# A change to a kernel

A Trainium2 kernel in raw Bass. Each change is traced through the code before it is run; then its result is given, and at the end why.

## The inputs

The reference program's inputs, by name, type and shape:

~~~text
x: float32 [1250, 512]
src: int32 [20000]
dst: int32 [20000]
edge_attr_4: float32 [20000, 4]
edge_attr_8: float32 [20000, 8]
L0_gnn_Wq: float32 [512, 512]
L0_gnn_Wk: float32 [512, 512]
L0_gnn_Wv: float32 [512, 512]
L0_gnn_Wo: float32 [512, 512]
L0_gnn_ln1_g: float32 [512]
L0_gnn_ln1_b: float32 [512]
L0_gnn_ln2_g: float32 [512]
L0_gnn_ln2_b: float32 [512]
L0_gnn_W1: float32 [512, 256]
L0_gnn_b1: float32 [256]
L0_gnn_W2: float32 [256, 512]
L0_gnn_b2: float32 [512]
L0_ffn_gate_w: float32 [8, 512]
L0_ffn_gate_b: float32 [8]
L0_ffn_w1: float32 [8, 512, 2048]
L0_ffn_b1: float32 [8, 2048]
L0_ffn_w2: float32 [8, 2048, 512]
L0_ffn_b2: float32 [8, 512]
L1_gnn_W_up0: float32 [128, 128]
L1_gnn_W_up1: float32 [128, 128]
L1_gnn_W_mlp1: float32 [8, 64]
L1_gnn_W_mlp2: float32 [64, 64]
L1_gnn_W_mlp3: float32 [64, 64]
L1_gnn_W_mlp4: float32 [64, 512]
L1_gnn_W_out0: float32 [256, 128]
L1_gnn_W_out1: float32 [256, 128]
L1_ffn_Wr_sp: float32 [512, 8]
L1_ffn_br_sp: float32 [8]
L1_ffn_Wr_fq: float32 [512, 8]
L1_ffn_br_fq: float32 [8]
L1_ffn_Ws1: float32 [512, 256]
L1_ffn_bs1: float32 [256]
L1_ffn_Ws2: float32 [256, 512]
L1_ffn_bs2: float32 [512]
L1_ffn_W1_sp: float32 [8, 512, 256]
L1_ffn_b1_sp: float32 [8, 256]
L1_ffn_W2_sp: float32 [8, 256, 512]
L1_ffn_b2_sp: float32 [8, 512]
L1_ffn_W1_fq: float32 [8, 512, 256]
L1_ffn_b1_fq: float32 [8, 256]
L1_ffn_W2_fq: float32 [8, 256, 512]
L1_ffn_b2_fq: float32 [8, 512]
~~~

## The kernel

This version passes the check below. Parts that the changes do not touch are left out, as marked.

~~~python
import math
from contextlib import ExitStack
import concourse.bass as bass
from concourse import mybir
F32 = mybir.dt.float32
F16 = mybir.dt.float16
F32R = mybir.dt.float32r
I32 = mybir.dt.int32
U32 = mybir.dt.uint32
ALU = mybir.AluOpType
ACT = mybir.ActivationFunctionType
X_AXIS = mybir.AxisListType.X
NODES, DIM, EDGES = 1250, 512, 20000
P = 125
TILES = NODES // P
KC = DIM // 128
HEADS, DK = 8, 64
LANES, EPP = 128, 2
HALFB, BLOCKS, REGIONS, REGION, CRING = 64, 2 * TILES, 4, 1024, 8
EMAIN = EDGES // LANES
ETAIL = EDGES - EMAIN * LANES
ECOLS = EMAIN + 1
FILLS = 4
BATCH = 16
GROUP = LANES * EPP
GROUPS = (EDGES + BLOCKS * (GROUP - 1)) // GROUP
GROUPS += GROUPS % 2
ETILES = GROUPS * EPP
SLOTS = ETILES * LANES
QUADS = -(-GROUPS // 4)
EHID = 64
ECHUNKS = -(-ETILES // 8)
REC = 16
EPS = 1e-5
CHUNKS = [(0, 512), (512, 512), (1024, NODES - 1024)]
# ... lines 36 to 41 stand in the diff
FF1 = 256
TT1 = (NODES + EXPERTS * (LANES - 1)) // LANES
TT1 += TT1 % 2
ROWS1 = TT1 * LANES
BANKS = ("sp", "fq")
SILU_2MOM = 1.679177
MUL = 128
class Chain:
    def __init__(self, engine, done):
        self.engine, self.done, self.n = engine, done, 0
    def __call__(self, instruction):
        instruction.then_inc(self.done, 1)
        self.n += 1
        self.engine.wait_ge(self.done, self.n)
def gnn_moe_gnn_moe(nc, I, out):
    top = ExitStack()
    used = {}
    def fresh(name):
        used[name] = used.get(name, 0) + 1
        return name if used[name] == 1 else f"{name}_{used[name]}"
    def tile_in(stack):
        return lambda name, shape, dt=F32: stack.enter_context(nc.sbuf_tensor(fresh(name), shape, dt))
    def bank_in(stack):
        return lambda name, shape, dt=F32: stack.enter_context(nc.psum_tensor(fresh(name), shape, dt))
    finished = []
    def sems_in(stack):
        def allocate(*names):
            handles = [nc.alloc_semaphore(name=fresh(n)) for n in names]
            stack.callback(finished.extend, handles)
            return handles
        return allocate
# ... lines 73 to 84 left out
    xin0 = dram("xin0", (EXPERTS * ROWS0 + 2 * NODES, DIM))
# ... lines 86 to 88 left out
    with top:
        sb = tile_in(top)
        X = sb("X", [P, TILES, DIM])
        FT = sb("FT", [128, KC, NODES])
        ident = sb("ident", [128, 128])
        ones = sb("ones", [128, 128])
        before = sb("before", [128, 128])
        earlier = sb("earlier", [128, 128])
        zeros = sb("zeros", [128, DIM])
# ... lines 98 to 102 left out
        def front(KT, V):
            with ExitStack() as st:
# ... lines 105 to 111 left out
                stats_done, root_done, applied, turned, turned_moved = sems_in(st)(
# ... lines 113 to 121 left out
                ge, oh, cum, again = (sb("ge", [LANES, BLOCKS + 1, ECOLS], F16), sb("oh", [LANES, BLOCKS, ECOLS], F16),
                                      sb("cum", [LANES, BLOCKS, ECOLS], F16), sb("again", [LANES, BLOCKS, ECOLS], F16))
                tmp = sb("tmp", [LANES, BLOCKS, ECOLS])
                rows, base, grp = sb("rows", [LANES, BLOCKS]), sb("base", [LANES, BLOCKS]), sb("grp", [LANES, BLOCKS])
# ... lines 126 to 133 left out
                W = [sb(f"Wqkv{i}", [128, KC, DIM]) for i in range(3)]
# ... lines 135 to 143 left out
                with nc.Block() as block:
# ... lines 145 to 171 left out
                    def _(pool):
# ... lines 173 to 185 left out
                        nc.gpsimd.affine_select(out=before[:], in_=before[:], compare_op=ALU.is_ge, fill=1.0,
                                                base=0, pattern=[[-1, 128]], channel_multiplier=1)
                        nc.gpsimd.affine_select(out=ident[:], in_=ident[:], compare_op=ALU.not_equal, fill=1.0,
                                                base=0, pattern=[[-1, 128]], channel_multiplier=1)
                        nc.gpsimd.affine_select(out=earlier[:], in_=earlier[:], compare_op=ALU.is_ge, fill=1.0,
                                                base=0, pattern=[[1, 128]], channel_multiplier=-1).then_inc(consts, 1)
# ... lines 192 to 347 left out
        def layer_norm(src, dst, gain=None, shift=None, add_to=None, turned_to=None, chunks=None, pool_work=None):
# ... lines 349 to 400 left out
        def turning(stack, src, dst, chunks, ready=None):
            chunks = chunks or [lambda t, k=k: src[:, t, 128 * k:128 * (k + 1)] for k in range(KC)]
            ps = bank_in(stack)("ps", [128, 4, 512])
            turned, moved = sems_in(stack)("turned", "moved")
# ... lines 405 to 547 left out
                S = sb("S", [P, 2, NODES])
# ... lines 549 to 626 left out
                        def step(r, par, h, earlier, after):
                            i = 2 * r + par
                            n = HEADS * i + h
                            if after >= 2:
                                pe.wait_ge(masked, n + 2)
                                ahead = (HEADS * par + h + 2) // HEADS
                                scores(ahead % 2, (h + 2) % HEADS, r + 1 + ahead // 2)
                            if earlier >= 2:
                                if h % 2 == 0:
                                    pe.wait_ge(copied, 2 * n)
                                if h == 2:
                                    pe.wait_ge(normed, i + 1)
                                values(par if h >= 2 else 1 - par, (h // 2 - 1) % PAIRS, h % 2)
                                if h == 1:
                                    spread_inverse(1 - par, i)
                            if after >= 1:
                                pe.wait_ge(copied, 2 * (n + 1))
                                pe.wait_ge(probs_ready, n + 2)
                                turn((h + 1) % HEADS)
# ... lines 646 to 688 left out
                        def step(r, par, h, earlier, after):
                            i = 2 * r + par
                            n = HEADS * i + h
                            if after >= 2:
                                dve.wait_ge(turned, 2 * (n + 1))
                                ahead = (HEADS * par + h + 2) // HEADS
                                mask(n + 2, ahead % 2, (h + 2) % HEADS, r + 1 + ahead // 2)
                            if h == 1 and earlier >= 2:
                                normalise(i - 1, 1 - par)
                            if after >= 1:
                                if earlier >= 3:
                                    dve.wait_ge(valued, pairs_before(r, par, h))
                                copy(n + 1, h + 1)
                            if h == 3 and i + 1 < TILES:
                                deepen(i + 1)
                            if h == HEADS - 1:
                                dve.wait_ge(probs_ready, n + 1)
                                nc.vector.reciprocal(rz[:], z[:, par, :]).then_inc(inverse, 1)
                                nc.vector.tensor_scalar(has[:], mx[:, par, h:h + 1], 1e20, None, ALU.is_lt).then_inc(inverse, 1)
                                dve.wait_ge(inverse, 3 * i + 2)
                                nc.vector.tensor_scalar(rz_wide[:], rz[:].unsqueeze(2).to_broadcast([P, HEADS, DK]),
                                                        has[:], None, ALU.mult).then_inc(inverse, 1)
# ... lines 711 to 733 left out
                        def step(r, par, h, earlier, after):
                            n = 2 * HEADS * r + HEADS * par + h
                            if h == 1 and earlier >= 2:
                                lift(2 * r + par - 1, 1 - par)
                            if after >= 2:
                                ahead = (HEADS * par + h + 2) // HEADS
                                exp(n + 2, ahead % 2, (h + 2) % HEADS)
                            if after >= 1:
                                if earlier >= 3:
                                    act.wait_ge(valued, pairs_before(r, par, h))
                                copy(n + 1, h + 1)
# ... lines 745 to 1016 left out
        def node_major_product(srcT, weights, k_chunks, dst, bias=None, add=None, pool_work=None):
            with ExitStack() as st:
                sb, pb = tile_in(st), bank_in(st)
                loaded, done, moved = sems_in(st)("w_loaded", "product_done", "product_moved")
                W = sb("Wnm", [128, k_chunks, DIM])
# ... lines 1022 to 1054 left out
        def feature_major_layer(srcT, weights, bias, dstT, m_chunks, function, sync_work=None, pool_work=None):
            with ExitStack() as st:
                sb, pb = tile_in(st), bank_in(st)
                loaded, turned, bias_ready, done, moved = sems_in(st)(
                    "w_loaded", "bias_turned", "bias_ready", "product_done", "product_moved")
                W = sb("Wfm", [128, KC, m_chunks * 128])
# ... lines 1061 to 1094 left out
        def gate(srcT, weights, weights_are_rows, bias, probs, best, bestI):
# ... lines 1096 to 1098 left out
            with ExitStack() as st:
                sb, pb = tile_in(st), bank_in(st)
                loaded, turned, w_ready, done, logits_in, exped, steps = sems_in(st)(
                    "w_loaded", "w_turned", "w_ready", "logits_done", "logits_in", "exped", "gate_steps")
                W = sb("Wg", [128, KC, per_tile])
# ... lines 1104 to 1108 left out
                with nc.Block() as block:
                    @block.sync
                    def _(sp):
                        for s in range(sets):
                            own = slice(EXPERTS * s, EXPERTS * (s + 1))
                            if weights_are_rows:
                                sp.dma_start(Wraw[:], weights[s]).then_inc(loaded, 16)
                            else:
                                sp.dma_start(W[:, :, own], weights[s].rearrange("(k p) n -> p k n", p=128)).then_inc(loaded, 16)
                            sp.dma_start(biasB[:, own], row(bias[s]).broadcast_to([P, EXPERTS])).then_inc(loaded, 16)
                    @block.tensor
                    def _(pe):
                        pe.wait_ge(loaded, 32 * sets)
                        if weights_are_rows:
# ... lines 1123 to 1125 left out
                            last.then_inc(turned, 1)
# ... lines 1127 to 1133 left out
                    def _(act):
                        if weights_are_rows:
                            act.wait_ge(turned, 1)
                            nc.scalar.activation(W[:], ps[:, 1, 0:KC * EXPERTS].rearrange("p (k e) -> p k e", k=KC),
                                                 ACT.Copy).then_inc(w_ready, 1)
# ... lines 1139 to 1141 left out
                    def _(dve):
                        step = Chain(dve, steps)
                        dve.wait_ge(loaded, 32 * sets)
                        dve.wait_ge(done, 1)
                        step(nc.vector.tensor_tensor(lg[:].rearrange("p (t s) e -> p t (s e)", s=sets),
                                                     ps[:P, 0, 0:TILES * per_tile].rearrange("p (t e) -> p t e", t=TILES),
                                                     biasB[:].unsqueeze(1).to_broadcast([P, TILES, per_tile]), ALU.add))
                        step(nc.vector.tensor_reduce(mx[:], lg[:], X_AXIS, ALU.max))
                        nc.vector.tensor_tensor(lg[:], lg[:], mx[:].unsqueeze(2).to_broadcast(wide),
                                                ALU.subtract).then_inc(logits_in, 1)
                        dve.wait_ge(exped, 1)
                        step(nc.vector.tensor_reduce(zs[:], probs[:], X_AXIS, ALU.add))
                        step(nc.vector.reciprocal(zs[:], zs[:]))
                        step(nc.vector.tensor_tensor(probs[:], probs[:], zs[:].unsqueeze(2).to_broadcast(wide), ALU.mult))
                        for n in range(n_rows):
                            best_of = nc.vector.max(best[:, n, :], probs[:, n, :])
                        step(best_of)
                        for n in range(n_rows):
                            index_of = nc.vector.max_index(bestI[:, n, :], best[:, n, :], probs[:, n, :])
                        step(index_of)
# ... lines 1162 to 1168 stand in the diff
                nc.gpsimd.memset(W2b[:], 0.0)
                nc.gpsimd.memset(W3b[:], 0.0).then_inc(blank, 1)
# ... lines 1171 to 1189 stand in the diff
                r, rest = divmod(step, 8)
                stage, x = divmod(rest, 2)
                batch = 2 * r + x
                cols = 64 * min(8, ETILES - 8 * batch)
                return r, stage, x, batch, cols
            def on_pe(pe, step):
                r, stage, x, batch, cols = where(step)
                if batch >= ECHUNKS:
                    return
                if step == 0:
                    pe.wait_ge(loaded, all_loaded)
# ... lines 1201 to 1212 stand in the diff
                r, stage, x, batch, cols = where(step)
                if batch >= ECHUNKS:
# ... lines 1215 to 1221 stand in the diff
                    dst = (h1[:, x, 0:cols], h2[:, x, 0:cols], h3[:, batch % 4, 0:cols])[stage - 1]
                    nc.scalar.activation(dst, banks[x][:, 0:cols], ACT.Silu, scale=scales[stage - 1]).then_inc(out[x], 1)
            def store(sp, batch):
                cols = 64 * min(8, ETILES - 8 * batch)
                sp.wait_ge(out[batch % 2], 4 * (batch // 2) + 4)
                sp.dma_start(h3_dram[:, 512 * batch:512 * batch + cols], h3[:, batch % 4, 0:cols]).then_inc(stored[batch % 4], 16)
            def all_stored(sp):
# ... lines 1229 to 1279 stand in the diff
                            step(nc.vector.tensor_tensor(oh[:, c], e8, idxF[:, :, c:c + 1].to_broadcast(wide), ALU.is_equal))
                        step(nc.vector.tensor_tensor(routed[:], oh[:, 0], oh[:, 1], ALU.add))
                        step(nc.vector.tensor_scalar(routed[:], routed[:], -1.0, None, ALU.add))
                        step(nc.vector.tensor_tensor(w8[:], oh[:, 0], best[:, :, 0:1].to_broadcast(wide), ALU.mult))
                        step(nc.vector.tensor_tensor(tmp[:], oh[:, 1], best[:, :, 1:2].to_broadcast(wide), ALU.mult))
# ... lines 1285 to 1327 stand in the diff
                            nc.tensor.transpose(ps[:EXPERTS, 0, 128 * t:128 * t + P], w8[:, t, :], ident[:P, :P])
                        for c in range(2):
                            if c == 1:
                                pe.wait_ge(first_out, 1)
# ... lines 1332 to 1370 stand in the diff
            for r in starts:
                m = min(128, target.shape[0] - r)
                sp.dma_start(target[r:r + m, :], zeros[:m, :]).then_inc(zeroed, 16)
            return 16 * len(starts)
        def row_scatter(stack, src, slots, choices, target):
            (sent,) = sems_in(stack)("rows_sent")
            def program(pool):
                for t in range(TILES):
                    for c in range(choices):
                        pool.indirect_dma_start(
                            out=target, out_offset=bass.IndirectOffsetOnAxis(ap=slots[:, t, c:c + 1], axis=0),
                            in_=src[:, t, :], in_offset=None).then_inc(sent, 16)
                pool.wait_ge(sent, 16 * TILES * choices)
            return program
# ... lines 1385 to 1395 stand in the diff
                x_loaded = sems_in(st)("x_loaded0", "x_loaded1")
# ... lines 1397 to 1409 stand in the diff
                flat = FT[:].rearrange("p k n -> p (k n)")
                xT, yT = (flat[:, KC * ROWS0 * i:KC * ROWS0 * (i + 1)].rearrange("p (k n) -> p k n", k=KC) for i in range(2))
                hid = sb("hid", [128, MC0, ROWS0])
                hid_ps, y_ps, turn_ps = pb("hid_ps", [128, 4, 512]), pb("y_ps", [128, 2, 512]), pb("turn_ps", [128, 2, 512])
                with nc.Block() as block:
                    def load_rows(sp, e, b):
                        rows = xin0[bass.ds(e * ROWS0, ROWS0), :].rearrange("(c p) d -> p c d", p=HALF0)
                        sp.dma_start(xe[b][:], rows).then_inc(x_loaded[b], 16)
                    def load_first(sp, e, b):
                        sp.dma_start(W1[b][:], I["L0_ffn_w1"][bass.ds(e, 1)].rearrange("a (k p) n -> p (a k) n", p=128)
                                     ).then_inc(w1_loaded[b], 16)
                    def load_second(sp, e, b):
                        sp.dma_start(W2[b][:], I["L0_ffn_w2"][bass.ds(e, 1)].rearrange("a (m p) n -> p (a m) n", p=128)
# ... lines 1423 to 1430 stand in the diff
                        load_second(sp, 1, 1)
                        with sp.Fori(0, EXPERTS // 2 - 1) as r:
                            for b in range(2):
                                sp.wait_ge(hid_done, MC0 * (2 * r + b + 1))
                                sp.sem_inc(tick, 1)
                                load_rows(sp, 2 * r + 2 + b, b)
                                load_first(sp, 2 * r + 2 + b, b)
                                sp.wait_ge(y_done, KC * (2 * r + b + 1))
                                sp.sem_inc(tick, 1)
                                load_second(sp, 2 * r + 2 + b, b)
                    @block.gpsimd
                    def _(pool):
                        with pool.Fori(0, EXPERTS // 2) as r:
                            for b in range(2):
                                pool.wait_ge(back_moved, 2 * (2 * r + b + 1) + 2)
                                pool.sem_inc(tick, 1)
                                rows = yout0[bass.ds((2 * r + b) * ROWS0, ROWS0), :].rearrange("(c p) d -> p c d", p=HALF0)
                                pool.dma_start(rows, ye[b][:]).then_inc(stored[b], 16)
                                pool.wait_ge(stored[b], 16 * (r + 1))
                                pool.sem_inc(y_free, 1)
                    @block.tensor
                    def _(pe):
                        pe.wait_ge(b_loaded, 32)
                        nc.tensor.transpose(y_ps[:, 0, 0:EXPERTS * MC0], b1raw[:], ident[:])
                        nc.tensor.transpose(y_ps[:, 1, 0:EXPERTS * KC], b2raw[:], ident[:EXPERTS * KC, :EXPERTS * KC]
                                            ).then_inc(b_turned, 1)
                        pe.wait_ge(b_ready, 2)
                        pe.sem_inc(back_moved, 2)
                        def turn(r, b):
                            e = 2 * r + b
                            pe.wait_ge(x_loaded[b], 16 * (r + 1))
                            for c in range(2):
# ... lines 1463 to 1467 left out
                                last.then_inc(x_turned, 1)
                        def back(e, x_tiles):
                            pe.wait_ge(y_moved, KC * (e + 1))
                            pe.wait_ge(x_moved, x_tiles)
                            for c in range(2):
# ... lines 1473 to 1475 left out
                                last.then_inc(back_done, 1)
                        def expert(r, b, is_first, is_last):
                            e = 2 * r + b
                            pe.wait_ge(w1_loaded[b], 16 * (r + 1))
                            pe.wait_ge(x_moved, 2 * (e + 1))
                            for m in range(MC0):
                                if m == 2 and not is_first:
                                    back(e - 1, 2 * (e + 1))
                                if m >= 4:
                                    pe.wait_ge(hid_moved, MC0 * e + m - 3)
# ... lines 1486 to 1488 left out
                                last.then_inc(hid_done, 1)
                            if not is_last:
                                turn(r + b, 1 - b)
                            pe.wait_ge(w2_loaded[b], 16 * (r + 1))
# ... lines 1493 to 1512 left out
                    def _(act):
# ... lines 1514 to 1517 left out
                        def rows_in(e):
# ... lines 1519 to 1548 left out
        def combine(picks, result=None):
            with ExitStack() as st:
                sb = tile_in(st)
                RING = 4
# ... lines 1553 to 1556 left out
                with nc.Block() as block:
# ... lines 1558 to 1565 left out
                    def _(pool):
                        for n, (t, source, slots, _) in enumerate(jobs):
                            if n >= RING:
                                pool.wait_ge(added, n - RING + 1)
                            pool.indirect_dma_start(
                                out=got[:, n % RING, :], out_offset=None, in_=source,
                                in_offset=bass.IndirectOffsetOnAxis(ap=slots(t), axis=0)).then_inc(arrived[n % RING], 16)
# ... lines 1573 to 1580 left out
        def mix_up(xT):
            with ExitStack() as st:
                sb, pb = tile_in(st), bank_in(st)
                loaded, done, moved, stored = sems_in(st)("w_loaded", "mixed", "mixed_moved", "mixed_stored")
                W = sb("Wup", [128, 2, MUL])
                rows = sb("rows", [P, TILES, DIM])
# ... lines 1587 to 1612 left out
        def messages(MSG):
            BATCH = 8
            FULL, REST = ETILES // BATCH, ETILES % BATCH
            OHY = 4
            with ExitStack() as st:
                sb, pb = tile_in(st), bank_in(st)
                RECS = sb("RECS", [128, ETILES, REC])
# ... lines 1620 to 1631 left out
                rows = sb("rows", [128, BATCH, DIM])
                lane = sb("lane", [128, HALFB])
                oh, ohy = sb("oh", [128, 2, BATCH, HALFB]), sb("ohy", [128, OHY, 4, HALFB])
# ... lines 1635 to 1845 left out
        def place_nodes(chosen, slots, expertI, sync_work=None):
            with ExitStack() as st:
                sb, pb = tile_in(st), bank_in(st)
                steps, oh_ready, totals = sems_in(st)("place_steps", "one_hots_ready", "totals_ready")
                wide = [P, TILES, EXPERTS]
                idxF = sb("idxF", [P, TILES])
                oh, before_me = sb("oh", wide), sb("before_me", wide)
                n, grp, gI, start = (sb("n", [P, EXPERTS]), sb("grp", [P, EXPERTS]), sb("gI", [P, EXPERTS], I32),
                                     sb("start", [P, EXPERTS]))
                slotF, ef = sb("slotF", [P, TILES]), sb("ef", [P, TT1])
# ... lines 1856 to 1904 left out
        def experts1(expertI, first):
            RING, STORES = 6, 3
            FC = FF1 // 128
            N = 2 * TT1
            with ExitStack() as st:
# ... lines 1910 to 1912 left out
                rows_in = sems_in(st)(*[f"rows_in{u}" for u in range(RING)])
                stored = sems_in(st)(*[f"rows_stored{u}" for u in range(STORES)])
                x_turned, x_moved, hid_done, hid_biased, hid_ready, hid_turned, hid_moved, y_done, y_moved = sems_in(st)(
# ... lines 1916 to 1926 left out
                with nc.Block() as block:
# ... lines 1928 to 1931 left out
                    def _(sp):
                        for n in range(N):
# ... lines 1934 to 1937 left out
                            rows = slice((n % TT1) * LANES, (n % TT1 + 1) * LANES)
# ... lines 1939 to 1946 left out
                    def _(pool):
                        for n in range(N):
                            rows = slice((n % TT1) * LANES, (n % TT1 + 1) * LANES)
# ... lines 1950 to 1954 left out
                    def _(pe):
# ... lines 1956 to 1963 left out
                        def up(n):
                            W, _, loaded = resident[n // TT1]
# ... lines 1966 to 1984 left out
                        def down(n):
                            W = resident[n // TT1][1]
# ... lines 1987 to 2006 left out
                    def _(act):
                        def x_back(n):
                            act.wait_ge(x_turned, n + 1)
                            if n >= 2:
                                act.wait_ge(hid_done, n - 1)
                            nc.scalar.activation(xT[:, n % 2, :, :], turn_ps[:, n % 2, :].rearrange("p (k n) -> p k n", k=KC),
                                                 ACT.Copy).then_inc(x_moved, 1)
                        x_back(0)
                        for s in range(N + 1):
                            if s + 1 < N:
                                x_back(s + 1)
                            if s >= 1:
                                act.wait_ge(hid_turned, s)
                                if s >= 3:
                                    act.wait_ge(y_done, s - 2)
                                nc.scalar.activation(hidT[:, (s - 1) % 2], back_ps[:, (s - 1) % 2, 0:FF1].rearrange(
                                    "p (m n) -> p m n", m=FC), ACT.Copy).then_inc(hid_moved, 1)
# ... lines 2024 to 2027 left out
                    def _(dve):
                        for s in range(N + 2):
                            if s < N:
                                dve.wait_ge(hid_done, s + 1)
# ... lines 2032 to 2035 left out
                            if s >= 2:
                                n = s - 2
                                dve.wait_ge(y_done, n + 1)
                                if n >= STORES:
                                    dve.wait_ge(stored[n % STORES], 16 * (n // STORES))
                                nc.vector.tensor_tensor(ye[n % STORES], y_ps[:, n % 2, :], b2B[n % RING][:], ALU.add
                                                        ).then_inc(y_moved, 1)
        whole_x = I["x"].rearrange("(t p) d -> p t d", p=P)
        with ExitStack() as attention:
            sb1 = tile_in(attention)
            KT, V = sb1("KT", [128, HEADS, NODES], F32R), sb1("V", [P, TILES, DIM])
            front(KT, V)
            LA = sb1("LA", [P, TILES, NODES])
            count_edges(LA)
            attend(KT, V, LA, FT)
        with ExitStack() as moe:
            sb1 = tile_in(moe)
            best, bestI = sb1("best", [P, TILES, 8]), sb1("bestI", [P, TILES, 8], U32)
            weight = sb1("weight", [P, TILES, 2])
            slot_in, slot_out = sb1("slot_in", [P, TILES, 2], I32), sb1("slot_out", [P, TILES, 2], I32)
            weights_of_first, load_first_weights = first_weights(moe)
            with ExitStack() as routing:
                sb2 = tile_in(routing)
# ... lines 2059 to 2066 stand in the diff
        with ExitStack() as graph:
            sb1 = tile_in(graph)
            with ExitStack() as up:
                sb2 = tile_in(up)
                N, NT = sb2("N", [P, TILES, DIM]), FT
                layer_norm(X, N, turned_to=NT, chunks=[lambda t: N[:, t, 0:MUL]] + [lambda t, m=m: N[:, t, MUL + m:DIM:3] for m in range(3)])
                mix_up(NT)
            MSG = sb1("MSG", [128, BLOCKS, DIM])
            messages(MSG)
            mix_out(MSG)
        with ExitStack() as ffn:
            sb1 = tile_in(ffn)
            best = sb1("best", [P, 2 * TILES, 8])
            first_bank, load_first_bank = bank_weights(ffn, BANKS[0])
            slots, experts = [], []
            for b in range(2):
                slots.append(sb1(f"slots{b}", [P, TILES, 1], I32))
                experts.append(sb1(f"expertI{b}", [P, TT1], I32))
            with ExitStack() as routing:
                sb2 = tile_in(routing)
                N, NT, hT = sb2("N", [P, TILES, DIM]), FT, sb2("hT", [128, 2, NODES])
                probs, bestI = sb2("probs", [P, 2 * TILES, EXPERTS]), sb2("bestI", [P, 2 * TILES, 8], U32)
                layer_norm(X, N, turned_to=NT)
# ... lines 2090 to 2120 left out
~~~

## The check

Each version is built for the chip and then run in the instruction-level simulator with its race detector on. The run must end, and the outputs must be finite and agree with the reference within bounds. A version can fail by a data race, a semaphore race, a deadlock, NaN or inf, wrong values, a read of memory that it has not written, or a refusal by the build. The simulator fills memory that was never written with NaN and refuses most reads of bytes that still belong to an earlier tile. The race detector takes semaphore waits and drains, with what follows from them, as order. Queue order serves between TensorE's matmuls and transposes, except in the row-tile case below; on another engine it does not order a compute instruction's write after an earlier compute instruction's read, whatever the distance. It also counts as data races, when nothing orders them, two engines on one PSUM bank and 32-partition quadrant, reads included; two matmuls from different row tiles of one tiling mode into one bank and quadrant; and two Pool instructions in which different Q7 cores both read or both write the same 16 partitions, the cores being counted from each operand's start partition. A wait on an engine's compute instruction covers its earlier compute instructions. Most reads of SBUF or PSUM bytes last written under another tensor's name are refused, padding included.

## Change 1, to the kernel above

~~~diff
--- before.py
+++ after.py
@@ -36,6 +36,7 @@
 EXPERTS = 8
 CAP0 = int(1.2 * NODES / EXPERTS)
 ROWS0 = CAP0 + 1
+SPLIT = 32
 HALF0 = ROWS0 // 2
 HID0 = 2048
 MC0 = HID0 // 128
@@ -1162,7 +1163,7 @@
         def edge_inputs(stack):
             sb = tile_in(stack)
             RECS = sb("RECS_mlp", [128, ETILES, REC])
-            W1b, W2b, W3b = sb("W1b", [2 * REC, 128]), sb("W2b", [128, 128]), sb("W3b", [128, 128])
+            W1b, W2b, W3b = sb("W1b", [128, 4, 128]), sb("W2b", [128, 128]), sb("W3b", [128, 128])
             blank, loaded = sems_in(stack)("mlp_blank", "mlp_loaded")
             def clear(pool):
                 nc.gpsimd.memset(W1b[:], 0.0)
@@ -1171,19 +1172,21 @@
             def load(sp):
                 sp.dma_start(RECS[:], rec_dram.rearrange("(p c) w -> p c w", p=128)).then_inc(loaded, 16)
                 sp.wait_ge(blank, 1)
+                for tile in range(8):
+                    half = tile % 2
+                    sp.dma_start(W1b[REC * tile + 8:REC * (tile + 1), tile // 2, EHID * half:EHID * (half + 1)], I["L1_gnn_W_mlp1"]).then_inc(loaded, 16)
                 for half in range(2):
                     mine = slice(EHID * half, EHID * (half + 1))
-                    sp.dma_start(W1b[REC * half + 8:REC * (half + 1), mine], I["L1_gnn_W_mlp1"]).then_inc(loaded, 16)
                     sp.dma_start(W2b[mine, mine], I["L1_gnn_W_mlp2"]).then_inc(loaded, 16)
                     sp.dma_start(W3b[mine, mine], I["L1_gnn_W_mlp3"]).then_inc(loaded, 16)
-            return (RECS, (W1b, W2b, W3b), loaded, 16 * 7), load, clear
+            return (RECS, (W1b, W2b, W3b), loaded, 16 * 13), load, clear
         def edge_layers(stack, inputs, banks):
             RECS, W, loaded, all_loaded = inputs
             sb = tile_in(stack)
             done = sems_in(stack)("layer_done0", "layer_done1")
             out = sems_in(stack)("layer_out0", "layer_out1")
             stored = sems_in(stack)(*[f"hidden_stored{b}" for b in range(4)])
-            fT, h1, h2 = sb("fTe", [2 * REC, 2, 512]), sb("h1e", [128, 2, 512]), sb("h2e", [128, 2, 512])
+            fT, h1, h2 = sb("fTe", [128, 2, 128]), sb("h1e", [128, 2, 512]), sb("h2e", [128, 2, 512])
             h3 = sb("h3e", [128, 4, 512])
             scales = (1 / math.sqrt(8), SILU_2MOM / math.sqrt(EHID), SILU_2MOM / math.sqrt(EHID))
             def where(step):
@@ -1201,12 +1204,16 @@
                 if 4 * r + stage > 0:
                     pe.wait_ge(out[x], 4 * r + stage)
                 if stage == 0:
+                    tiles = cols // 64
+                    last = nc.tensor.transpose(banks[x][0:REC * tiles, 0:128],
+                                               RECS[:, 8 * batch:8 * batch + tiles, :].rearrange("p t w -> p (t w)"), ident[:])
+                elif stage == 1:
                     for j in range(cols // 128):
-                        last = nc.tensor.transpose(banks[x][:2 * REC, 128 * j:128 * (j + 1)],
-                                                   RECS[:, 8 * batch + 2 * j:8 * batch + 2 * j + 2, :].rearrange("p t w -> p (t w)"),
-                                                   ident[:])
+                        used = REC * cols // 64
+                        last = nc.tensor.matmul(banks[x][:, 128 * j:128 * (j + 1)], W[0][0:used, j, :], fT[0:used, x, :],
+                                                start=True, stop=True)
                 else:
-                    src = (fT, h1, h2)[stage - 1]
+                    src = (h1, h2)[stage - 2]
                     last = nc.tensor.matmul(banks[x][:, 0:cols], W[stage - 1][:], src[:, x, 0:cols], start=True, stop=True)
                 last.then_inc(done[x], 1)
             def on_act(act, step):
@@ -1215,7 +1222,8 @@
                     return
                 act.wait_ge(done[x], 4 * r + stage + 1)
                 if stage == 0:
-                    nc.scalar.activation(fT[:, x, 0:cols], banks[x][:2 * REC, 0:cols], ACT.Copy).then_inc(out[x], 1)
+                    used = REC * cols // 64
+                    nc.scalar.activation(fT[0:used, x, :], banks[x][0:used, 0:128], ACT.Copy).then_inc(out[x], 1)
                 else:
                     if stage == 3 and batch >= 4:
                         act.wait_ge(stored[batch % 4], 16 * (batch // 4))
@@ -1229,51 +1237,70 @@
                 for b in range(4):
                     sp.wait_ge(stored[b], 16 * len(range(b, ECHUNKS, 4)))
             return on_pe, on_act, store, all_stored
-        def place_choices(best, bestI, weight, slot_in, slot_out, sync_work, pool_work, edges):
-            SPLIT = 32
+        def place_choices(N, best, bestI, weight, slot_in, slot_out, sync_work, edges):
             with ExitStack() as st:
                 sb, pb = tile_in(st), bank_in(st)
-                steps, numbered, w8_ready, turned, first_out, rows_in, compared, ranked = sems_in(st)(
-                    "place_steps", "nodes_numbered", "w8_ready", "turned", "first_out", "rows_in", "compared", "ranked")
-                zeroed, upper_in, lower_in = sems_in(st)("zeroed", "upper_in", "lower_in")
+                steps, numbered, w8_ready, turned, first_out, second_out, compared, ranked = sems_in(st)(
+                    "place_steps", "nodes_numbered", "w8_ready", "turned", "first_out", "second_out", "compared", "ranked")
+                upper_in, lower_in, unit_in, rows_in, owned, own_ready, bases_ready, slot_steps, sent = sems_in(st)(
+                    "upper_in", "lower_in", "unit_in", "rows_in", "owned", "own_ready", "bases_ready", "slot_steps", "rows_sent")
                 idxF = sb("idxF", [P, TILES, 2])
                 oh = sb("oh", [P, 2, TILES, EXPERTS])
                 w8, tmp, routed = (sb("w8", [P, TILES, EXPERTS]), sb("tmp", [P, TILES, EXPERTS]),
                                    sb("routed", [P, TILES, EXPERTS]))
                 w8T = sb("w8T", [SPLIT + EXPERTS, NODES], F32R)
                 ohT = sb("ohT", [SPLIT + EXPERTS, 2, NODES], F32R)
+                unit = sb("unit", [SPLIT + EXPERTS, EXPERTS], F32R)
+                (zeroed,) = sems_in(st)("zeroed")
                 junk, same = sb("junk", [P, NODES]), sb("same", [P, P])
                 own = sb("own", [P, TILES, 2])
                 parts = sb("parts", [P, TILES, 2, 3])
                 rank, keep = sb("rank", [P, TILES, 2]), sb("keep", [P, TILES, 2])
-                slotF, node, nodeF = (sb("slotF", [P, TILES, 2]), sb("node", [P, TILES, 2], I32),
-                                      sb("nodeF", [P, TILES, 2]))
+                base, node, nodeF = (sb("base", [P, TILES, 2]), sb("node", [P, TILES, 2], I32),
+                                     sb("nodeF", [P, TILES, 2]))
+                place, kept = sb("place", [P, TILES, 2]), sb("kept", [P, TILES, 2])
                 ps = pb("ps", [128, 2, 2048])
                 wide = [P, TILES, EXPERTS]
-                (slots_ready,) = sems_in(st)("slots_ready")
+                OWN = 1280
                 layer_pe, layer_act, store_hidden, all_stored = edge_layers(st, edges, [ps[:, x, 1536:2048] for x in range(2)])
                 LAYERS = 8 * -(-ECHUNKS // 2)
+                FIRST, SECOND = 8, 24
                 with nc.Block() as block:
                     @block.sync
                     def _(sp):
+                        sync_work(sp)
                         for b in range(ECHUNKS):
                             store_hidden(sp, b)
-                            if b == 7:
-                                sync_work(sp)
                         all_stored(sp)
                     @block.gpsimd
                     def _(pool):
+                        step = Chain(pool, slot_steps)
+                        column = zeros[:SPLIT + EXPERTS, 0:1]
+                        nc.gpsimd.tensor_copy(unit[:], column.to_broadcast([SPLIT + EXPERTS, EXPERTS]))
+                        nc.gpsimd.tensor_copy(w8T[:], column.to_broadcast([SPLIT + EXPERTS, NODES])).then_inc(zeroed, 1)
+                        nc.gpsimd.tensor_copy(ohT[:], column.unsqueeze(2).to_broadcast([SPLIT + EXPERTS, 2, NODES])).then_inc(zeroed, 1)
                         nc.gpsimd.iota(node[:], pattern=[[P, TILES], [NODES, 2]], base=EXPERTS * ROWS0,
                                        channel_multiplier=1).then_inc(numbered, 1)
-                        pool.wait_ge(slots_ready, 1)
-                        pool_work(pool)
+                        pool.wait_ge(bases_ready, 1)
+                        for t in range(TILES):
+                            pool.wait_ge(ranked, 2 * (t + 1))
+                            mine = place[:, t, :]
+                            step(nc.gpsimd.tensor_tensor(mine, parts[:, t, :, 0], parts[:, t, :, 1], ALU.add))
+                            step(nc.gpsimd.tensor_tensor(mine, mine, parts[:, t, :, 2], ALU.add))
+                            step(nc.gpsimd.tensor_scalar(kept[:, t, :], mine, CAP0 - 0.5, None, ALU.is_lt))
+                            step(nc.gpsimd.tensor_tensor(mine, mine, base[:, t, :], ALU.add))
+                            step(nc.gpsimd.tensor_tensor(mine, mine, kept[:, t, :], ALU.mult))
+                            step(nc.gpsimd.tensor_tensor(mine, mine, nodeF[:, t, :], ALU.add))
+                            step(nc.gpsimd.tensor_copy(slot_in[:, t, :], mine))
+                            for c in range(2):
+                                pool.indirect_dma_start(
+                                    out=xin0, out_offset=bass.IndirectOffsetOnAxis(ap=slot_in[:, t, c:c + 1], axis=0),
+                                    in_=N[:, t, :], in_offset=None).then_inc(sent, 16)
+                        pool.wait_ge(sent, 16 * 2 * TILES)
                     @block.vector
                     def _(dve):
                         step = Chain(dve, steps)
                         step(nc.vector.memset(parts[:], 0.0))
-                        nc.vector.tensor_copy(w8T[:], zeros[:SPLIT + EXPERTS, 0:1].to_broadcast([SPLIT + EXPERTS, NODES]))
-                        nc.vector.tensor_copy(ohT[:], zeros[:SPLIT + EXPERTS, 0:1].unsqueeze(2).to_broadcast([SPLIT + EXPERTS, 2, NODES])
-                                              ).then_inc(zeroed, 1)
                         step(nc.vector.tensor_copy(idxF[:], bestI[:, :, 0:2]))
                         e8 = count[:P, 0:EXPERTS].unsqueeze(1).to_broadcast(wide)
                         for c in range(2):
@@ -1285,43 +1312,52 @@
                         step(nc.vector.tensor_tensor(w8[:], w8[:], tmp[:], ALU.add))
                         step(nc.vector.tensor_tensor(w8[:], w8[:], routed[:], ALU.add))
                         dve.sem_inc(w8_ready, 1)
+                        dve.wait_ge(zeroed, 1)
+                        for first in (0, SPLIT):
+                            rows = slice(first, first + EXPERTS)
+                            nc.vector.tensor_copy(unit[rows, :], ident[rows, rows]).then_inc(unit_in, 1)
                         dve.wait_ge(numbered, 1)
                         step(nc.vector.tensor_copy(nodeF[:], node[:]))
+                        step(nc.vector.scalar_tensor_tensor(out=base[:], in0=idxF[:], scalar=float(ROWS0), in1=nodeF[:],
+                                                            op0=ALU.mult, op1=ALU.subtract))
+                        dve.sem_inc(bases_ready, 1)
                         dve.wait_ge(upper_in, 1)
                         nc.vector.tensor_tensor(w8T[SPLIT:SPLIT + EXPERTS, :].rearrange("e (t n) -> e t n", n=P),
                                                 ps[:EXPERTS, 0, 0:128 * TILES].rearrange("e (t n) -> e t n", n=128)[:, :, 0:P],
                                                 w8T[0:EXPERTS, :].bitcast(F32).rearrange("e (t n) -> e t n", n=P), ALU.subtract
                                                 ).then_inc(lower_in, 1)
+                        for c, copied in enumerate((first_out, second_out)):
+                            dve.wait_ge(copied, 1)
+                            nc.vector.tensor_copy(ohT[SPLIT:SPLIT + EXPERTS, c, :], ohT[0:EXPERTS, c, :]).then_inc(rows_in, 1)
+                        dve.wait_ge(owned, 1)
+                        own8 = ps[:P, 1, OWN:OWN + EXPERTS * TILES].rearrange("p (t e) -> p t e", e=EXPERTS)
+                        for c in range(2):
+                            step(nc.vector.tensor_tensor(tmp[:], own8, oh[:, c], ALU.mult))
+                            step(nc.vector.tensor_reduce(own[:, :, c], tmp[:], X_AXIS, ALU.add))
+                        dve.sem_inc(own_ready, 1)
                         for n in range(2 * TILES):
                             t, c = n // 2, n % 2
                             mine = own[:, t, c:c + 1]
-                            dve.wait_ge(ranked, n + 1)
+                            dve.wait_ge(compared, n + 1)
                             full = ps[:P, n % 2, 0:NODES]
-                            step(nc.vector.tensor_tensor(same[:], full[:, P * t:P * (t + 1)], ident[:P, :P], ALU.mult))
-                            step(nc.vector.tensor_reduce(mine, same[:], X_AXIS, ALU.add))
                             if t > 0:
-                                step(nc.vector.tensor_scalar(junk[:, 0:P * t], full[:, 0:P * t], mine, None, ALU.is_ge, ALU.add,
-                                                             accum_out=parts[:, t, c, 0:1]))
-                            step(nc.vector.tensor_scalar(junk[:, 0:NODES - P * t], full[:, P * t:NODES], mine, None,
-                                                         ALU.is_gt, ALU.add, accum_out=parts[:, t, c, 1:2]))
-                            step(nc.vector.scalar_tensor_tensor(out=same[:], in0=full[:, P * t:P * (t + 1)], scalar=mine,
-                                                                in1=earlier[:P, :P], op0=ALU.is_equal, op1=ALU.mult))
-                            dve.sem_inc(compared, 1)
-                            step(nc.vector.tensor_reduce(parts[:, t, c, 2:3], same[:], X_AXIS, ALU.add))
+                                nc.vector.tensor_scalar(junk[:, 0:P * t], full[:, 0:P * t], mine, None, ALU.is_ge, ALU.add,
+                                                        accum_out=parts[:, t, c, 0:1])
+                            nc.vector.tensor_scalar(junk[:, P * t:NODES], full[:, P * t:NODES], mine, None,
+                                                    ALU.is_gt, ALU.add, accum_out=parts[:, t, c, 1:2])
+                            nc.vector.scalar_tensor_tensor(out=same[:], in0=full[:, P * t:P * (t + 1)], scalar=mine,
+                                                           in1=earlier[:P, :P], op0=ALU.is_equal, op1=ALU.mult,
+                                                           accum_out=parts[:, t, c, 2:3]).then_inc(ranked, 1)
+                        dve.wait_ge(ranked, 2 * TILES)
                         step(nc.vector.tensor_reduce(rank[:], parts[:], X_AXIS, ALU.add))
                         step(nc.vector.tensor_scalar(keep[:], rank[:], CAP0 - 0.5, None, ALU.is_lt))
-                        step(nc.vector.scalar_tensor_tensor(out=slotF[:], in0=idxF[:], scalar=float(ROWS0), in1=rank[:],
+                        step(nc.vector.scalar_tensor_tensor(out=rank[:], in0=idxF[:], scalar=float(ROWS0), in1=rank[:],
                                                             op0=ALU.mult, op1=ALU.add))
-                        step(nc.vector.tensor_tensor(slotF[:], slotF[:], keep[:], ALU.mult))
-                        step(nc.vector.tensor_copy(slot_out[:], slotF[:]))
+                        step(nc.vector.tensor_tensor(slot_out[:], rank[:], keep[:], ALU.mult))
                         step(nc.vector.tensor_tensor(weight[:], best[:, :, 0:2], keep[:], ALU.mult))
-                        step(nc.vector.tensor_scalar(keep[:], keep[:], -1.0, 1.0, ALU.mult, ALU.add))
-                        step(nc.vector.tensor_tensor(keep[:], keep[:], nodeF[:], ALU.mult))
-                        step(nc.vector.tensor_tensor(slot_in[:], slotF[:], keep[:], ALU.add))
-                        dve.sem_inc(slots_ready, 1)
                     @block.tensor
                     def _(pe):
-                        for step in range(0, 8):
+                        for step in range(0, FIRST):
                             layer_pe(pe, step)
                         pe.wait_ge(w8_ready, 1)
                         for t in range(TILES):
@@ -1332,39 +1368,45 @@
                             for t in range(TILES):
                                 last = nc.tensor.transpose(ps[:EXPERTS, 1, 128 * t:128 * t + P], oh[:, c, t, :], ident[:P, :P])
                             last.then_inc(turned, 1)
-                        for step in range(8, 16):
+                        for step in range(FIRST, SECOND):
                             layer_pe(pe, step)
-                        pe.wait_ge(rows_in, 1)
+                        pe.wait_ge(unit_in, 2)
                         pe.wait_ge(lower_in, 1)
+                        pe.wait_ge(second_out, 1)
+                        for t in range(TILES):
+                            last = nc.tensor.matmul(ps[:P, 1, OWN + EXPERTS * t:OWN + EXPERTS * (t + 1)], w8T[:, P * t:P * (t + 1)],
+                                                    unit[:], start=True, stop=True)
+                        last.then_inc(owned, 1)
+                        pe.wait_ge(rows_in, 2)
                         for n in range(2 * TILES):
                             t, c = n // 2, n % 2
+                            if n == 1:
+                                pe.wait_ge(own_ready, 1)
                             if n >= 2:
-                                pe.wait_ge(compared, n - 1)
+                                pe.wait_ge(ranked, n - 1)
                             for c0, cn in CHUNKS:
                                 last = nc.tensor.matmul(ps[:P, n % 2, c0:c0 + cn], ohT[:, c, P * t:P * (t + 1)],
                                                         w8T[:, c0:c0 + cn], start=True, stop=True)
-                            last.then_inc(ranked, 1)
-                            for step in range(16 + 3 * n, 16 + 3 * (n + 1)):
+                            last.then_inc(compared, 1)
+                            for step in range(SECOND + 3 * n, SECOND + 3 * (n + 1)):
                                 layer_pe(pe, step)
-                        for step in range(16 + 6 * TILES, LAYERS):
+                        for step in range(SECOND + 6 * TILES, LAYERS):
                             layer_pe(pe, step)
                     @block.scalar
                     def _(act):
-                        for step in range(0, 8):
+                        for step in range(0, FIRST):
                             layer_act(act, step)
                         act.wait_ge(turned, 1)
                         def row_of_tiles(bank):
                             return ps[:EXPERTS, bank, 0:128 * TILES].rearrange("e (t n) -> e t n", n=128)[:, :, 0:P]
                         def by_tile(rows):
                             return rows.rearrange("e (t n) -> e t n", n=P)
-                        act.wait_ge(zeroed, 1)
+                        act.wait_ge(zeroed, 2)
                         nc.scalar.activation(by_tile(w8T[0:EXPERTS, :]), row_of_tiles(0), ACT.Copy).then_inc(upper_in, 1)
-                        nc.scalar.activation(by_tile(ohT[0:EXPERTS, 0, :]), row_of_tiles(1), ACT.Copy)
-                        nc.scalar.activation(by_tile(ohT[SPLIT:SPLIT + EXPERTS, 0, :]), row_of_tiles(1), ACT.Copy).then_inc(first_out, 1)
+                        nc.scalar.activation(by_tile(ohT[0:EXPERTS, 0, :]), row_of_tiles(1), ACT.Copy).then_inc(first_out, 1)
                         act.wait_ge(turned, 2)
-                        nc.scalar.activation(by_tile(ohT[0:EXPERTS, 1, :]), row_of_tiles(1), ACT.Copy)
-                        nc.scalar.activation(by_tile(ohT[SPLIT:SPLIT + EXPERTS, 1, :]), row_of_tiles(1), ACT.Copy).then_inc(rows_in, 1)
-                        for step in range(8, LAYERS):
+                        nc.scalar.activation(by_tile(ohT[0:EXPERTS, 1, :]), row_of_tiles(1), ACT.Copy).then_inc(second_out, 1)
+                        for step in range(FIRST, LAYERS):
                             layer_act(act, step)
         def fill_zeros(sp, target, zeroed):
             starts = range(0, target.shape[0], 128)
@@ -1385,11 +1427,14 @@
         def first_weights(stack):
             sb = tile_in(stack)
             W1, W2 = sb("W1_0", [128, KC, HID0]), sb("W2_0", [128, MC0, DIM])
-            w1_loaded, w2_loaded = sems_in(stack)("w1_loaded0", "w2_loaded0")
+            w1_loaded, w2_loaded, b_loaded = sems_in(stack)("w1_loaded0", "w2_loaded0", "b_loaded")
+            b1raw, b2raw = sb("b1raw", [EXPERTS * MC0, 128]), sb("b2raw", [EXPERTS * KC, 128])
             def load(sp):
+                sp.dma_start(b1raw[:], I["L0_ffn_b1"].rearrange("e (m p) -> (e m) p", p=128)).then_inc(b_loaded, 16)
+                sp.dma_start(b2raw[:], I["L0_ffn_b2"].rearrange("e (m p) -> (e m) p", p=128)).then_inc(b_loaded, 16)
                 sp.dma_start(W1[:], I["L0_ffn_w1"][0].rearrange("(k p) n -> p k n", p=128)).then_inc(w1_loaded, 16)
                 sp.dma_start(W2[:], I["L0_ffn_w2"][0].rearrange("(m p) n -> p m n", p=128)).then_inc(w2_loaded, 16)
-            return (W1, W2, w1_loaded, w2_loaded), load
+            return (W1, W2, w1_loaded, w2_loaded, b1raw, b2raw, b_loaded), load
         def experts0(first):
             with ExitStack() as st:
                 sb, pb = tile_in(st), bank_in(st)
@@ -1397,13 +1442,13 @@
                 w1_loaded = [first[2], *sems_in(st)("w1_loaded1")]
                 w2_loaded = [first[3], *sems_in(st)("w2_loaded1")]
                 stored = sems_in(st)("stored0", "stored1")
-                (b_loaded, b_turned, b_ready, x_turned, x_moved, hid_done, hid_moved, y_done, y_moved, back_done,
+                (b_turned, b_ready, x_turned, x_moved, hid_done, hid_moved, y_done, y_moved, back_done,
                  back_moved, y_free, tick) = sems_in(st)(
-                    "b_loaded", "b_turned", "b_ready", "x_turned", "x_moved", "hid_done", "hid_moved", "y_done",
+                    "b_turned", "b_ready", "x_turned", "x_moved", "hid_done", "hid_moved", "y_done",
                     "y_moved", "back_done", "back_moved", "y_free", "tick")
                 W1 = [first[0], sb("W1_1", [128, KC, HID0])]
                 W2 = [first[1], sb("W2_1", [128, MC0, DIM])]
-                b1raw, b2raw = sb("b1raw", [EXPERTS * MC0, 128]), sb("b2raw", [EXPERTS * KC, 128])
+                b1raw, b2raw, b_loaded = first[4:]
                 b1T, b2T = sb("b1T", [128, EXPERTS * MC0]), sb("b2T", [128, EXPERTS * KC])
                 xe = [sb(f"xe{i}", [HALF0, 2, DIM]) for i in range(2)]
                 ye = [sb(f"ye{i}", [HALF0, 2, DIM]) for i in range(2)]
@@ -1423,8 +1468,6 @@
                                      ).then_inc(w2_loaded[b], 16)
                     @block.sync
                     def _(sp):
-                        sp.dma_start(b1raw[:], I["L0_ffn_b1"].rearrange("e (m p) -> (e m) p", p=128)).then_inc(b_loaded, 16)
-                        sp.dma_start(b2raw[:], I["L0_ffn_b2"].rearrange("e (m p) -> (e m) p", p=128)).then_inc(b_loaded, 16)
                         for b in range(2):
                             load_rows(sp, b, b)
                         load_first(sp, 1, 1)
@@ -2059,8 +2102,7 @@
                 N, probs = sb2("N", [P, TILES, DIM]), sb2("probs", [P, TILES, EXPERTS])
                 edges, load_edges, clear_edges = edge_inputs(routing)
                 dense(N, probs, best, bestI, load_edges, clear_edges)
-                to_experts = row_scatter(routing, N, slot_in, 2, xin0)
-                place_choices(best, bestI, weight, slot_in, slot_out, load_first_weights, to_experts, edges)
+                place_choices(N, best, bestI, weight, slot_in, slot_out, load_first_weights, edges)
             experts0(weights_of_first)
             combine([(yout0, lambda t, c=c: slot_out[:, t, c:c + 1], lambda t, c=c: weight[:, t, c:c + 1]) for c in range(2)])
         recycle()
~~~

### Trace

1. Hunks in order.
- `SPLIT = 32` becomes global.
- `W1b` becomes [128, 4, 128], filled by 8 DMAs; `loaded` total 16·13.
- `fTe` becomes [128, 2, 128]; stage 0 is one transpose, stage 1 up to four matmuls; the ACT copy is resized.
- `place_choices`: new tiles `unit`, `base`, `place`, `kept`; new semaphores; `OWN = 1280`, `FIRST, SECOND = 8, 24`.
- SP runs `sync_work` first.
- Pool zeroes `unit`, `w8T`, `ohT`, computes `slot_in` and scatters into `xin0`.
- DVE fills `unit`, `base`, lower `ohT`, `own`; its rank loop loses the `step` waits.
- PE gains the `own` matmuls; `compared` and `ranked` swap roles.
- ACT drops the lower `ohT` copies.
- `b1raw`, `b2raw`, `b_loaded` move to `first_weights`; the `row_scatter` call goes.

2. Sizes. GROUPS = (20000 + 20·255)//256 = 98, ETILES = 196, ECHUNKS = 25, LAYERS = 104. PE runs steps 0..7, 8..23, 24..83, 84..103; ACT runs 0..7, 8..103. The last batch, 24, has 4 tiles, cols = 256, used = 64.

3. `loaded`: 1 + 8 + 4 = 13 DMAs, matching `16 * 13`. Tile 0 writes rows 8:16, slab 0, columns 0:64; tile 7 writes rows 120:128, slab 3, columns 64:128. All follow `sp.wait_ge(blank, 1)`; the memset of `W1b[:]` precedes the increment on Pool. The transpose puts record tile τ at rows 16τ..16τ+15. Slab j is nonzero only for tiles 2j and 2j+1, so output block j has the earlier layout. Batch 24 reads `fT[0:64, 0, :]`, which its copy wrote. The zero rows now multiply other tiles' records; the earlier K = 32 form also multiplied every record column, so no new column enters.

4. Layer banks. `ps` has 2048 fp32 per x, four banks each; the layers use `1536:2048`, banks 3 and 7. The stage-1 matmuls all start at row 0 with `start=True, stop=True` on disjoint columns; nothing accumulates. `pe.wait_ge(out[x], 4 * r + stage)` is unchanged and orders them after the `fT` copy.

5. Zeroing on Pool. The operands are SBUF; the outputs are F32R via `tensor_copy`. Whether the build accepts F32R output from Pool, the Trainium skill does not say. All three copies read `zeros[:40, 0:1]` from partition 0, so each Q7 core meets the same partitions. `zeroed` = 1 comes on the `w8T` copy and covers `unit`; DVE waits for it before writing `unit`. ACT waits `zeroed` 2 before writing `w8T` and `ohT`. DVE's writes to rows 32:40 follow `upper_in` and `first_out`/`second_out`, which come after that wait. These are ordered.

6. `unit`. `ident[32:40, 32:40]` goes to `unit[32:40, :]`, giving an 8×8 identity in both halves, with rows 8:32 zero. The matmul `w8T[:, tile]` × `unit` sums the upper and lower parts, shape [125, 8], at columns 1280..1359 of `ps[:, 1]`. That is bank 6 (1024..1535), which the one-hot transposes also use up to column 1276. Does it collide with ACT's read? `pe.wait_ge(second_out, 1)` precedes it, and that is ACT's last read of those banks. `unit_in` 2 and `lower_in` 1 cover the inputs.

7. Bank reuse in the rank loop. n = 0 writes banks 0..2; ACT's read is covered by `upper_in`, DVE's by `lower_in`. n = 1 writes 1024..1249 in bank 6 while `own8` lives there; `pe.wait_ge(own_ready, 1)` follows the chained DVE reads. For n ≥ 2, `pe.wait_ge(ranked, n - 1)` covers DVE trip n−2, the previous reader of that x. PSUM is closed.

8. Cycles. PE waits `second_out`; ACT gives it after `turned` 2, before step 8. PE steps 8..23 need only ACT and `stored`. `rows_in` reaches 2 after both DVE copies, which do not wait on `owned`. `compared` and `ranked` each reach 20. Pool waits `ranked` 2, 4, …, 20 and `sent` 320 for 20 DMAs. No cycle appears. `w8_ready`, `bases_ready`, `own_ready` are sequencer increments placed after a `Chain` wait.

9. The DVE rank loop. Removed with the old body: every `step(...)` wait. What remains per trip is `dve.wait_ge(compared, n + 1)` and `.then_inc(ranked, 1)` on the last instruction. Within a trip the writes are disjoint: `junk[:, 0:P*t]`, `junk[:, P*t:NODES]`, `same`, and three different `parts` columns. Across trips they overlap:
- n = 0 (t = 0): writes `junk[:, 0:1250]` and `same[:]`.
- n = 1 (t = 0): writes `junk[:, 0:1250]` and `same[:]` again.
Is trip 1 ordered after trip 0? Its only wait is `compared` ≥ 2. PE gives that after waiting `own_ready` and layer semaphores, none of which follows DVE trip 0. In general, trip n waits `compared` n+1, and PE waited `ranked` n−1 before it, which covers trips up to n−2. Trip n−1 is never covered: trip 11 (t = 5) writes all of `junk` and `same` with only trip 9 behind a semaphore, and trip 19 likewise has only trip 17. The layer steps between link PE, ACT and SP only. So consecutive trips write the same SBUF bytes with no wait or drain between them. The check names semaphore waits and drains as order and grants queue order to TensorE instructions; for other engines it names a write after a read as unordered. The Trainium skill, "VectorE: DVE Perf Modes", states that the per-op drain is no data-visibility fence. Whether the detector exempts a same-engine write after write is not stated. The kernel's own lines show such a pair nowhere left unguarded in the printed old loop, where each `junk` write was stepped. This is a race candidate present on every schedule.

10. Pool slot arithmetic. `mine` = rank + idx·188 − node, times `kept`, plus node: kept rows give idx·188 + rank, dropped rows give node, as before. Each op is chained, and the indirect DMA follows the wait on the `slot_in` copy. `parts[:, t]` is read after `ranked` 2(t+1), which covers both choices; later DVE trips write other tiles' columns. For t = 0 column 0 holds the memset zero. `base` and `nodeF` come through `bases_ready`. `is_lt` in a Pool `tensor_scalar` and the fp32-to-int32 copy have no stated rule.

11. DVE tail. `dve.wait_ge(ranked, 2 * TILES)` precedes the reduce over `parts`. `rank` is rewritten in place after the chained `keep`. `slot_out` receives an integer-valued product. `is_equal` against `own` needs the same bits as the diagonal of `full`: both sum upper and lower with unit weights over the same 40 rows.

12. Biases. `b1raw` and `b2raw` add 1 KiB per partition in the `moe` scope, loaded once; `pe.wait_ge(b_loaded, 32)` still matches two DMAs. `W1b` grows 1.5 KiB and `fTe` shrinks 3 KiB; the total cannot be formed.

13. Weighing. A refusal of the Pool F32R write or of `accum_out` on `scalar_tensor_tensor` would come first, but no printed rule forbids either. Counts, banks and values close. The open item is step 9: trip 1's writes to `junk` and `same` after trip 0's, with no semaphore path. The forecast is a data race there; a pass is expected only if same-engine overwrites count as ordered.

Verdict before the run: it fails with a data race (chance of passing: 42 in 100).

### Result

The version failed with a data race.

~~~text
RaceCondition: Single-core race (core 0)
WRITE(junk) without proper synchronization with prior op WRITE(junk) which is DVE instruction #1026, but this WRITE is only synchronized with DVE instructions through #1025.
Prior Instruction I-6205 : DVE TensorScalarPtr wait:S[compared]>=1 out=[dt.float32@junk_set:[[1250, 125], [1, 1250]], dt.float32@parts_set+1:[[60, 125], [1, 1]]] in=[dt.float32@ps_3_set:[[4096, 125], [1, 1250]], dt.float32@own_set:[[20, 125], [1, 1]]] op0=AluOpType.is_gt reverse0=False op1=AluOpType.add reverse1=False apply_transpose=False is_tensor_scalar_addr=False is_scalar_tensor_tensor=False is_tensor_tensor_scan=False negate_second_output=False 
Current Instruction I-6208 : DVE TensorScalarPtr wait:S[compared]>=2 out=[dt.float32@junk_set:[[1250, 125], [1, 1250]], dt.float32@parts_set+4:[[60, 125], [1, 1]]] in=[dt.float32@ps_3_set+2048:[[4096, 125], [1, 1250]], dt.float32@own_set+1:[[20, 125], [1, 1]]] op0=AluOpType.is_gt reverse0=False op1=AluOpType.add reverse1=False apply_transpose=False is_tensor_scalar_addr=False is_scalar_tensor_tensor=False is_tensor_tensor_scan=False negate_second_output=False 
~~~

## Trying a fix

Step 9 found this fault: DVE #1026 is trip 0's `junk` write (`compared` >= 1), and trip 1's (`compared` >= 2) is ordered only through #1025. Trip n needs trip n-1's completion, for `same` too; a wait on `ranked` supplies it without space for second buffers.

~~~diff
--- before.py
+++ after.py
@@ -1339,4 +1339,6 @@
                             t, c = n // 2, n % 2
                             mine = own[:, t, c:c + 1]
+                            if n > 0:
+                                dve.wait_ge(ranked, n)
                             dve.wait_ge(compared, n + 1)
                             full = ps[:P, n % 2, 0:NODES]
~~~

`ranked` reaches n with the last instruction of trip n-1, and that covers the earlier ones, so both scratch tiles are free before trip n writes them. The awaited increment precedes the wait on DVE, so no cycle arises, and no count or space total changes. Within a trip the writes stay disjoint. What remains is a fault hidden behind the first: the accumulator output of `scalar_tensor_tensor`, the Pool arithmetic or the new `own` values. A pass is likelier than not. Chance of passing: 80 in 100.

The patched version passed the check.

The run confirms that the wait on `ranked` orders the scratch writes, `same` included, and that none of the feared second faults stops the check; the patched version was not run on a chip. The patch cures the fault with both tiles left single. It gives up the overlap of one trip's instructions with the next trip's, but keeps them free of waits within a trip. No other printed place needs the same mend.

## Why change 1 failed

The deciding rule comes from the check and the message: queue order on DVE does not order a write after an earlier write to the same bytes. In the kernel before the change, the `Chain` wait after each write of `junk` and `same` gave that order.

Only the checker objects. No printed line of the new `place_choices` reads `junk` or `same`; the results leave through `accum_out` into separate `parts` columns, so the order of those writes cannot alter an output.

The trace in hindsight. Step 9 decided it and holds. The message settles its doubt: a same-engine write after write on DVE is not exempt. The patched version keeps the Pool F32R copies, the Pool `is_lt`, the int32 copy and `accum_out` on `scalar_tensor_tensor`, so the build accepts them; on the chip they are not run. The overlap on `same` was not reported, and the patched version orders it by the same wait. Step 3 rested on printed lines: the `W1b` memset stands in the diff, and the `W2b` and `W3b` memsets stand in the kernel. Step 5's reading of the Q7 cores applies the rule that the check states, and the pass agrees with it. Step 12 left the space total unformed, and the patch adds nothing to it.

To carry over. When per-instruction waits are removed from a DVE loop, list every tile each trip writes, never-read scratch outputs included, and find which earlier trip the remaining cross-engine semaphore path covers. If it covers only trip n−2, and no wait of DVE's own or drain covers trip n−1, a scratch tile shared by consecutive trips is an unordered write after write.
